# A change to a kernel

A Trainium2 kernel in raw Bass. Each change is traced through the code before it is run; then its result is given, and at the end why.

## The inputs

The reference program's inputs, by name, type and shape:

~~~text
L0_attn_x: float32 [2, 1024, 256]
L0_attn_Wq: float32 [256, 256]
L0_attn_Wk: float32 [256, 256]
L0_attn_Wv: float32 [256, 256]
L0_attn_Wo: float32 [256, 256]
L0_ffn_w_gate_up: float32 [2048, 256]
L0_ffn_w_down: float32 [256, 1024]
L1_attn_Wq: float32 [2048, 256]
L1_attn_Wk: float32 [512, 256]
L1_attn_Wv: float32 [512, 256]
L1_attn_Wo: float32 [256, 2048]
L1_attn_Wkc: float32 [32, 128]
L1_attn_Wgslc: float32 [16, 256]
L1_attn_Wgswa: float32 [16, 256]
L1_ffn_w_gate: float32 [1024, 256]
L1_ffn_w_up: float32 [1024, 256]
L1_ffn_w_down: float32 [256, 1024]
L2_attn_W_in: float32 [256, 4640]
L2_attn_b_in: float32 [4640]
L2_attn_conv_w: float32 [2560, 4]
L2_attn_conv_b: float32 [2560]
L2_attn_A_log: float32 [32]
L2_attn_D_param: float32 [32]
L2_attn_dt_bias: float32 [32]
L2_attn_norm_w: float32 [2048]
L2_attn_W_out: float32 [2048, 256]
L2_attn_b_out: float32 [256]
L2_attn_mup_vector: float32 [4640]
L2_ffn_w1: float32 [704, 256]
L2_ffn_w2: float32 [704, 256]
L2_ffn_w3: float32 [256, 704]
L3_attn_Ws: float32 [256, 32]
L3_attn_Wa: float32 [256, 32]
L3_attn_Wo: float32 [256, 256]
L3_attn_bo: float32 [256]
L3_ffn_router_w: float32 [256, 16]
L3_ffn_W1: float32 [16, 256, 512]
L3_ffn_W2: float32 [16, 512, 256]
~~~

## The kernel

This version passes the check below. Parts that the changes do not touch are left out, as marked.

~~~python
import numpy as np
from contextlib import ExitStack
import concourse.bass as bass
# ... lines 4 to 9 stand in the diff
T = 2048
NT = 16
# ... lines 12 to 17 stand in the diff
    def wait(self, tokens):
        for sem, value in tokens:
            if value > self.seen.get(id(sem), 0):
                self.seen[id(sem)] = value
                self.queue.append(lambda e, s=sem, v=value: e.wait_ge(s, v))
    def __call__(self, f, *tokens, mark=True):
        self.wait(flat(tokens))
        if not mark:
            self.queue.append(f)
            return None
        self.count += 1
        self.queue.append(lambda e, s=self.sem: f(e).then_inc(s, 1))
        return (self.sem, self.count)
    def last(self):
        return (self.sem, self.count)
def flat(tokens):
    for t in tokens:
        if t is None:
            continue
        if isinstance(t, list):
            yield from flat(t)
        else:
            yield t
class Ring:
    def __init__(self, bufs):
        self.bufs, self.free, self.at = bufs, [[] for _ in bufs], -1
    def take(self):
        self.at = (self.at + 1) % len(self.bufs)
        return self.at, self.bufs[self.at], self.free[self.at]
    def done(self, i, *tokens):
        self.free[i] = list(flat(tokens))
class Banks:
    def __init__(self, view, n):
        self.view, self.n, self.free, self.at = view, n, [[] for _ in range(n)], 0
    def take(self, two=True):
        w = 2 if two else 1
        self.at += self.at % w
        i = self.at % self.n
        self.at = i + w
        at = slice(i, i + w)
        return at, self.view[:, i * 512:(i + w) * 512], [self.free[j] for j in range(i, i + w)]
    def done(self, at, *tokens):
        for j in range(at.start, at.stop):
            self.free[j] = list(flat(tokens))
class K:
    def __init__(self, nc, ctx, ins, outs):
        self.nc, self.ins, self.outs = nc, ins, outs
        self.A = ctx.enter_context(nc.sbuf_tensor("arena", [128, END], F32))
        self.PS = ctx.enter_context(nc.psum_tensor("ps", [128, 8, 512], F32))
        mk = lambda n: ctx.enter_context(nc.semaphore(n))
        self.pe = Lane("pe", mk("s_pe"))
        self.act = Lane("act", mk("s_act"))
        self.dve = Lane("dve", mk("s_dve"))
        self.pool = Lane("pool", mk("s_pool"))
        self.sp = Lane("sp", mk("s_sp"))
# ... lines 73 to 78 stand in the diff
        v = self.A[:, at:at + n]
        if len(shape) == 2:
            v = v.rearrange("p (a b) -> p a b", a=shape[0])
        elif len(shape) == 3:
            v = v.rearrange("p (a b c) -> p a b c", a=shape[0], b=shape[1])
        return v
    def dma(self, name, out, in_, *tokens, lane=None):
        if name not in self.dsem:
            self.dsem[name] = [self.mk("d_" + name), 0]
        s = self.dsem[name]
        s[1] += 16
        (lane or self.sp)(lambda e, sem=s[0]: e.dma_start(out, in_).then_inc(sem, 16), *tokens, mark=False)
        return (s[0], s[1])
    def barrier(self):
        lanes = [self.pe, self.act, self.dve, self.pool]
        marks = [l.last() for l in lanes]
        for l in lanes + [self.sp]:
            l.wait(marks)
    def consts(self):
        pool, dve = self.pool, self.dve
        self.ident = self.sb(CONST0, 128)
        self.mask = self.sb(CONST0 + 128, 128)
        self.ones = self.sb(CONST0 + 256, 128)
        self.eps = self.sb(CONST0 + 384, 1)
        self.eps8 = self.sb(CONST0 + 385, 1)
        self.zero1 = self.sb(CONST0 + 386, 1)
        self.misc = CONST0 + 400
        t0 = pool(lambda e: e.memset(self.ident, 0.0))
        t1 = pool(lambda e: e.memset(self.mask, 0.0))
        pool(lambda e: e.memset(self.ones, 1.0))
        pool(lambda e: e.memset(self.eps, 1e-5))
        pool(lambda e: e.memset(self.zero1, 0.0))
        pool(lambda e: e.affine_select(out=self.ident, in_=self.ident, compare_op=ALU.not_equal, fill=1.0,
                                       base=0, pattern=[[-1, 128]], channel_multiplier=1), t0)
        t = pool(lambda e: e.affine_select(out=self.mask, in_=self.mask, compare_op=ALU.is_ge, fill=NEG,
# ... lines 114 to 125 stand in the diff
            t = dve(lambda e, i=i: e.bn_aggr(mv[:, i, :], st[:, i, :]), t)
        t = act(lambda e: e.activation(sd, mv[:, :, 1], ACT.Sqrt, bias=self.eps), t)
        trs = dve(lambda e: e.reciprocal(sd, sd), t)
        tl = []
        tm = self.dve.last()
        for i0 in range(0, NT, 4):
            pend = []
            (b0, p0, f0), (b1, p1, f1) = ps.take(), ps.take()
            for i in range(i0, i0 + 4):
                if XN is None:
                    k, xn, fr = tmp.take()
                else:
                    xn, fr = XN[:, i, :], []
                t = dve(lambda e, i=i, xn=xn: e.tensor_scalar(xn, X[:, i, :], mv[:, i, 0:1], sd[:, i:i + 1],
                                                              ALU.subtract, ALU.mult), trs, tm, fr)
                for c, (p, f) in enumerate(((p0, f0), (p1, f1))):
                    t2 = pe(lambda e, p=p, xn=xn, c=c, j=i - i0: e.transpose(
                        p[:, j * 128:j * 128 + 128], xn[:, c * 128:c * 128 + 128], self.ident), t, f)
                if XN is None:
                    tmp.done(k, t2)
            a = act(lambda e, p=p0, i0=i0: e.activation(XNT[:, 0, i0 * 128:i0 * 128 + 512], p, ACT.Copy), t2)
            b = dve(lambda e, p=p1, i0=i0: e.tensor_copy(XNT[:, 1, i0 * 128:i0 * 128 + 512], p), t2)
            ps.done(b0, a)
            ps.done(b1, b)
            tl += [a, b]
        return tl
    def flush(self):
        for f in self.later:
            f()
        self.later = []
    def proj(self, ps, lhsT, rhs, n, nk, *tokens):
        for k in range(nk):
            t = self.pe(lambda e, k=k, a=lhsT(k), b=rhs(k): e.matmul(ps, a, b, start=(k == 0), stop=(k == nk - 1)),
                        *tokens, mark=(k == nk - 1))
        return t
    def project_add(self, X, first, n, ring, lhsT, rhs, nk, *tokens):
        for i in range(0, n, 2):
            pi, p, pf = ring.take()
            for j in range(2):
                t = self.proj(p[:, j * 256:j * 256 + 256], lambda k: lhsT(i + j, k), rhs, 256, nk, pf, *tokens)
            x = X[:, first + i:first + i + 2, :]
            t2 = self.dve(lambda e, p=p, x=x: e.tensor_tensor(x, x, p.rearrange("p (a b) -> p a b", a=2), ALU.add), t)
            ring.done(pi, t2)
        return t
    def ffn(self, X, XNT, nf, wg, wu, wd, rows, gate, work, tw, out_scale=None):
        pe, act, dve = self.pe, self.act, self.dve
        g_r = Ring([self.PS[:, i, :] for i in (0, 1)])
        u_r = Ring([self.PS[:, i, :] for i in (2, 3)])
        d_r = Ring([self.PS[:, i, :] for i in (4, 5, 6, 7)])
        tmp = Ring([self.sb(work + 512 * i, 512) for i in range(3)])
        H = Ring([self.sb(work + 1536 + 512 * nf * i, nf, 512) for i in range(2)])
        def up(tt):
            hi, h, hf = H.take()
            done = []
            tok = slice(tt * 512, tt * 512 + 512)
            for f in range(nf):
                r = rows(f)
                gi, g, gf = g_r.take()
                ui, u, uf = u_r.take()
                tg = self.proj(g[:r, :], lambda k: wg(k, f), lambda k: XNT[:, k, tok], 512, 2, gf, tw)
                tu = self.proj(u[:r, :], lambda k: wu(k, f), lambda k: XNT[:, k, tok], 512, 2, uf, tw)
                ti, s, sf = tmp.take()
                ta = act(lambda e, s=s, g=g, r=r: e.activation(s[:r, :], g[:r, :], gate), tg, sf)
                g_r.done(gi, ta)
                td = dve(lambda e, s=s, u=u, r=r, f=f: e.tensor_tensor(h[:r, f, :], s[:r, :], u[:r, :], ALU.mult),
                         ta, tu, hf)
                u_r.done(ui, td)
                tmp.done(ti, td)
            return tt, hi, h, td
        def down(tt, hi, h, th):
            t = self.project_add(X, tt * 4, 4, d_r, lambda i, k: h[:rows(k), k, i * 128:i * 128 + 128],
                                 lambda k: wd(k)[:rows(k), :], nf, th, tw)
            H.done(hi, t)
        prev = None
        for tt in range(4):
            cur = up(tt)
            if prev:
                down(*prev)
            prev = cur
        down(*prev)
    def attend(self, units, nh, work, score, scale, pscale, pv, rings, npt=4, after=None):
        pe, act, dve, pool = self.pe, self.act, self.dve, self.pool
        s_r, t_r = rings
# ... lines 209 to 213 left out
        def scores(n, u, h):
            qt = u[-1]
# ... lines 216 to 218 left out
            for c in range(0, nk, 512):
                w = min(512, nk - c)
                t = pe(lambda e, c=c, w=w: e.matmul(s[:, c:c + w], q, k(c, c + w), start=True, stop=True), sf, tk,
                       mark=(c + 512 >= nk))
# ... lines 223 to 225 left out
            st = self.sb(small + (n % 2) * 32, 4, 8)
# ... lines 227 to 246 left out
        def blocks(n, u, tp):
            qt = u[-1]
            P = PB[n % 2]
            pts = {}
            def tr(j):
                ti, tp_, tf = t_r.take()
# ... lines 253 to 255 left out
                pi, PT, pf = PTr.take()
# ... lines 257 to 266 left out
            def mul(j):
                pi, PT, t2 = pts[j]
# ... lines 269 to 277 left out
        for n, u in enumerate(units):
            tp = []
# ... lines 280 to 300 left out
    def layer0(self, X, XNT):
        pe, act, dve, pool = self.pe, self.act, self.dve, self.pool
        I = self.ins
        Wq, Wa, Wb = (self.sb(WA0 + 1024 * i, 2, 512) for i in range(3))
        Wv = self.sb(WA0 + 3072, 2, 256)
        Wo = self.sb(WA0 + 4096, 4, 256)
        Tq, Tc, Ts = (self.sb(WA0 + 5120 + 1024 * i, 1024) for i in range(3))
        tmp = Ring([self.sb(WA0 + 8192 + 512 * i, 512) for i in range(2)])
        Wgu = self.sb(WF0, 2, 2048)
        Wd = self.sb(WF0 + 4096, 8, 256)
        tw = [self.dma("w_a", Wq, I["l0_wq"]), self.dma("w_a", Wa, I["l0_wa"]), self.dma("w_a", Wb, I["l0_wb"]),
# ... lines 312 to 315 left out
        self.barrier()
# ... lines 317 to 320 left out
        work = WK0 + 13312
        s_r = Banks(self.PS[:, 0:4, :].rearrange("p a b -> p (a b)"), 4)
        t_r = Ring([self.PS[:, i, :] for i in (4, 5, 6)])
        o_r = Ring([self.PS[:, 7, :]])
# ... lines 325 to 327 left out
        def make_qk(b, ht):
            free = state.get("qfree")
            done = []
            for tt in range(2):
                tok = slice(b * 1024 + tt * 512, b * 1024 + tt * 512 + 512)
                o = slice(tt * 512, tt * 512 + 512)
                W = slice(ht * 128, ht * 128 + 128)
                si, s, sf = s_r.take()
                ta = self.proj(s[:, 0:512], lambda k: Wa[:, k, W], lambda k: XNT[:, k, tok], 512, 2, sf, tw)
                tb = self.proj(s[:, 512:1024], lambda k: Wb[:, k, W], lambda k: XNT[:, k, tok], 512, 2, sf, tw)
                ti, tm, tf_ = tmp.take()
                t1 = dve(lambda e, s=s, o=o: e.tensor_tensor(Kt[:, o], s[:, 0:512], Tc[:, o], ALU.mult), ta, free)
                t2 = dve(lambda e, s=s, o=o, tm=tm: e.tensor_tensor(tm, s[:, 512:1024], Ts[:, o], ALU.mult), tb, tf_)
# ... lines 341 to 352 left out
        def make_v(b):
            for i in range(8):
                oi, o, of = t_r.take()
                tok = slice(b * 1024 + i * 128, b * 1024 + i * 128 + 128)
# ... lines 357 to 361 left out
        cur = {}
        def score(u, h):
            b, ht, qt = u
# ... lines 365 to 370 left out
        def pv(u, j, PT, t2):
            b, ht, qt = u
            if j == 0:
                cur["o"] = o_r.take()
            oi, o, of = cur["o"]
# ... lines 376 to 395 left out
        units = [(b, ht, qt) for b in range(2) for ht in range(4) for qt in range(8)]
        self.attend(units, 4, work, score, 1.0, lambda u, h: None, pv, (s_r, t_r), 3, after_score)
        self.barrier()
# ... lines 399 to 401 left out
        self.barrier()
    def layer1(self, X, XNT):
        pe, act, dve, pool = self.pe, self.act, self.dve, self.pool
        I = self.ins
        Wq = self.sb(WA0, 2, 2048)
        Wk, Wv = self.sb(WA0 + 4096, 2, 512), self.sb(WA0 + 5120, 2, 512)
        Wo = self.sb(WA0 + 6144, 16, 256)
        Tc, Ts = self.sb(WA0 + 10240, 1024), self.sb(WA0 + 11264, 1024)
        Wg = self.sb(WA0 + 12288, 2, 32)
        tmp = Ring([self.sb(EX0 + 512 * i, 512) for i in range(2)])
        Wgu = self.sb(WF0, 2, 2048)
        Wd = self.sb(WF0 + 4096, 8, 256)
        for dst, src in ((Wq, "l1_wq"), (Wk, "l1_wk"), (Wv, "l1_wv"), (Wo, "l1_wo"), (Tc, "l1_tc"), (Ts, "l1_ts"),
                         (Wg, "l1_wg")):
            tw = self.dma("w_a", dst, I[src])
# ... lines 417 to 419 left out
        self.barrier()
# ... lines 421 to 424 left out
        G = self.sb(WK0 + 13312, 16, 16)
        work = WK0 + 13568
        s_r = Banks(self.PS[:, 0:4, :].rearrange("p a b -> p (a b)"), 4)
        t_r = Ring([self.PS[:, i, :] for i in (4, 5, 6)])
        o_r = Ring([self.PS[:, 7, :]])
        state, cur = {}, {}
# ... lines 431 to 436 left out
        tg = dve(lambda e: e.tensor_tensor(G, sg[:, :, 0:16], sg[:, :, 16:32], ALU.add), t)
        state["sg"] = tg
        act.wait([tg])
        scale = float(np.float32(1.0) / np.sqrt(np.float32(128.0)))
        def rotate(W, dst, b, tt, *free):
# ... lines 442 to 448 left out
            t2 = dve(lambda e: e.tensor_tensor(tm[64:128, :], s[0:64, 0:512], Ts[0:64, o], ALU.mult), t, tf_)
# ... lines 450 to 506 left out
        units = [(b, g, qt) for b in range(2) for g in range(4) for qt in range(8)]
        self.attend(units, 4, work, score, 1.0,
                    lambda u, h: G[:, u[0] * 8 + u[2], u[1] * 4 + h:u[1] * 4 + h + 1], pv, (s_r, t_r), 3, after_score)
        self.barrier()
# ... lines 511 to 513 left out
        self.barrier()
    def layer2(self, X, XNT):
        pe, act, dve, pool = self.pe, self.act, self.dve, self.pool
        I = self.ins
# ... lines 518 to 531 left out
        for dst, src in ((Win, "l2_win"), (Wout, "l2_wout"), (vec, "l2_vec"), (dv, "l2_dt"), (bout, "l2_bout")):
# ... lines 533 to 539 left out
        self.barrier()
# ... lines 541 to 550 left out
        Y = self.sb(WK0 + 16400, 2, 1024)
# ... lines 552 to 565 left out
        W = [self.sb(WK0 + 512 * i, 16, 32) for i in range(6)]
# ... lines 567 to 574 left out
        te = act(lambda e: e.activation(W[2], W[1], ACT.Exp), t)
# ... lines 576 to 585 left out
        t2 = dve(lambda e: e.tensor_scalar(W[0], W[0], 0.0, None, ALU.max), tv)
# ... lines 587 to 607 left out
        self.barrier()
        def raw(col, tile, slot, b, *free):
            for tt in range(2):
                tok = slice(b * 1024 + tt * 512, b * 1024 + tt * 512 + 512)
# ... lines 612 to 646 left out
        def conv_x(b, g):
            XC = XCs[g % 2]
# ... lines 649 to 658 left out
        def prep(b, g, c4):
# ... lines 660 to 664 left out
            def load():
                q = slice(32 * gg, 32 * gg + 32)
                for r in range(4):
                    S_["crep"] = self.dma("crep%d" % c4, Crep[32 * r:32 * r + 32, w5], BC[q, ct, w5], S_["bc"],
                                          last.get(("crep", c4)))
                if c4 == 0:
                    gi, sg, gf = sel.take()
                    S_["sg"] = (gi, sg, pool(lambda e: e.tensor_copy(sg.rearrange("p (a b) -> p a b", a=4),
                        self.ident[:, 32 + 4 * g:36 + 4 * g].unsqueeze(2).broadcast_to([128, 4, 32])), gf))
# ... lines 674 to 682 left out
            def cp():
                gi, sg, tsg = S_["sg"]
# ... lines 685 to 709 left out
        def main(b, g, c4):
            XC = XCs[g % 2]
            bt, ct = g // 4, 2 + g // 4
            q = slice(32 * (g % 4), 32 * (g % 4) + 32)
            L = {}
# ... lines 715 to 718 left out
            def one(c):
                o = slice(c * 128, c * 128 + 128)
                di, bd, df = Bd.take()
# ... lines 722 to 727 left out
                tm = dve(lambda e: e.tensor_tensor(LT[:, :, c, :], LT[:, :, c, :],
# ... lines 729 to 731 left out
                if c < 7:
                    si, sp_, sf = sR.take()
                    for h in range(4):
                        tS = pe(lambda e, h=h: e.matmul(sp_[32 * h:32 * h + 32, :], bd[:, h, :],
                                XD[:, c, h * 64:h * 64 + 64], start=True, stop=True), tbd, S_["txd", c], sf,
                                mark=(h == 3))
# ... lines 738 to 741 left out
            def two(c):
# ... lines 743 to 757 left out
                if c < 7:
                    si, sp_, tS = L["s", c]
                    hi, hn, hf = Hb.take()
                    for h in range(4):
                        qq, cc = slice(32 * h, 32 * h + 32), slice(64 * h, 64 * h + 64)
                        if c == 0:
                            th = dve(lambda e, qq=qq, cc=cc: e.tensor_copy(hn[qq, cc], sp_[qq, :]), tS, hf)
                        else:
                            th = dve(lambda e, qq=qq, cc=cc: e.scalar_tensor_tensor(hn[qq, cc], hcur[0][qq, cc],
# ... lines 767 to 770 left out
            def gate(s):
                tile = 2 * g + s
                tok = slice(b * 1024 + c4 * 512, b * 1024 + c4 * 512 + 512)
# ... lines 774 to 781 left out
            def end(s):
# ... lines 783 to 785 left out
                yi, y, _ = L["y"][s]
                t1 = dve(lambda e: e.scalar_tensor_tensor(Y[:, s, w5], XC[:, s, w5], Dv[:, tile:tile + 1], y, ALU.mult,
                                                          ALU.add), L["t"], last.get(("y", c4)))
                yR.done(yi, t1)
                t2 = dve(lambda e: e.tensor_tensor(Y[:, s, w5], Y[:, s, w5], z, ALU.mult), t1, tz)
# ... lines 791 to 799 left out
        def final(b, g, c4):
            w5 = slice(c4 * 512, c4 * 512 + 512)
            L = {}
# ... lines 803 to 805 left out
            def var():
                ai, p, af = aR.take()
                for i in range(4):
                    for s in range(2):
                        qi, sq, tq = L["q", s]
                        t = pe(lambda e, i=i, s=s, sq=sq: e.matmul(p[:, 2 * i:2 * i + 2],
                               sq[:, i * 128:i * 128 + 128], self.ones[:, 0:2], start=(s == 0), stop=(s == 1)), tq, af)
# ... lines 813 to 815 left out
                t = dve(lambda e: e.tensor_scalar(r, p[:, 0:8], 1.0 / 256.0, 1e-5, ALU.mult, ALU.add), t, rf)
# ... lines 817 to 819 left out
            def out(i):
                ri, r, tr = L["r"]
                ai, p, af = aR.take()
                ty = [S_["fin", c4, 0], S_["fin", c4, 1]]
                for j in range(2):
                    c = c4 * 512 + (i + j) * 128
                    t = self.proj(p[:, j * 256:j * 256 + 256], lambda k: Y[:, k, c:c + 128],
                                  lambda k: Wout[:, 2 * g + k, :], 256, 2, af, ty)
                for j in range(2):
                    x = X[:, b * 8 + c4 * 4 + i + j, :]
                    t2 = dve(lambda e, x=x, j=j: e.scalar_tensor_tensor(x, p[:, j * 256:j * 256 + 256],
                             r[:, 2 * (i + j):2 * (i + j) + 1], x, ALU.mult, ALU.add), t, tr)
# ... lines 832 to 837 left out
        for n, (b, g, c4) in enumerate(halves):
            if (g, c4) == (0, 0):
                last["bc"] = [last.get(k) for k in (("main", 1), ("crep", 0), ("crep", 1))]
                conv_bc(b)
                if b == 0:
                    merge(conv_x(b, g))
                merge(prep(b, g, 0))
            nxt = halves[n + 1] if n + 1 < len(halves) else None
            lists = [main(b, g, c4)]
            if nxt and nxt != (1, 0, 0):
                lists.append(prep(*nxt))
            if c4 == 0 and n + 2 < len(halves):
                lists.append(conv_x(*halves[n + 2][:2]))
            if n:
                lists.append(final(*halves[n - 1]))
            merge(*lists)
        merge(final(*halves[-1]))
        self.barrier()
        st = self.sb(WK0, 8)
        tmp = self.sb(WK0 + 512, 1408)
        ps = Ring([self.PS[:, i, :] for i in (0, 1)])
        tf = self.dma("w_f", W3, I["l2_w3"])
        dve.wait([tf])
        for n, w in enumerate((W12[:, :, 0:704], W12[:, :, 704:1408], W3)):
            cols = 768 if n == 2 else 704
            axis = AX.XY
            t = dve(lambda e, n=n, w=w: e.tensor_reduce(st[:, n:n + 1], w, AX.XY, ALU.add, apply_absolute_value=True))
            pi, p, pf = ps.take()
            t = pe(lambda e, n=n, p=p: e.matmul(p[:, 0:1], self.ones, st[:, n:n + 1], start=True, stop=True), t, pf)
            t = dve(lambda e, p=p: e.tensor_scalar(st[:, 3:4], p[:, 0:1], 1.0 / 180224.0, 1e-8, ALU.mult, ALU.add), t)
            ps.done(pi, t)
            t1 = dve(lambda e: e.tensor_scalar(st[:, 4:5], st[:, 3:4], 0.5, None, ALU.mult), t)
            t2 = dve(lambda e: e.tensor_scalar(st[:, 5:6], st[:, 3:4], -0.5, None, ALU.mult), t)
            a, k = (6, 256) if n == 2 else (2, 704)
            tm = tmp[:, 0:1408] if n < 2 else self.sb(WK0 + 512, 1536)
            tm = tm.rearrange("p (a b) -> p a b", a=a)
            t = dve(lambda e, w=w, tm=tm: e.tensor_scalar(tm, w, st[:, 5:6], None, ALU.is_lt), t1, t2)
            t = dve(lambda e, w=w, tm=tm: e.scalar_tensor_tensor(w, w, st[:, 4:5], tm, ALU.is_gt, ALU.subtract), t)
        self.barrier()
        r = lambda f: 64 if f == 5 else 128
        self.ffn(X, XNT, 6, lambda k, f: W12[:, k, f * 128:f * 128 + r(f)],
                 lambda k, f: W12[:, k, 704 + f * 128:704 + f * 128 + r(f)], lambda k: W3[:, k, :],
                 r, ACT.Sigmoid, WK0, tf)
        self.barrier()
# ... lines 882 to 962 stand in the diff
                cur["o"] = o_r.take()
            oi, o, of = cur["o"]
            t = pe(lambda e: e.matmul(o[:, 0:256], PT, XN[:, b * 8 + j, :], start=(j == 0), stop=(j == qt)), t2, of)
            if j == qt:
                st = self.sb(self.misc + (qt % 2) * 32, 4, 8)
                ni, n, nf = nb.take()
                tr = dve(lambda e: e.reciprocal(st[:, 2, 0:1], st[:, 1, 0:1]), t)
                ta = dve(lambda e: e.tensor_scalar(n[:, 0:256], o[:, 0:256], st[:, 2, 0:1], None, ALU.mult), tr, nf)
                o_r.done(oi, ta)
                oi, o, of = o_r.take()
                for c in range(2):
                    tb = pe(lambda e, c=c, o=o: e.transpose(o[:, c * 128:c * 128 + 128], n[:, c * 128:c * 128 + 128],
                                                            self.ident), ta, of)
                tc = act(lambda e, o=o: e.activation(n[:, 256:512], o[:, 0:256], ACT.Copy), tb)
                o_r.done(oi, tc)
                oi, o, of = o_r.take()
                td = self.proj(o[:, 0:256], lambda k: n[:, 256 + k * 128:384 + k * 128], lambda k: Wo[:, k, :], 256, 2,
                               of, tc)
                nb.done(ni, td)
# ... lines 982 to 1034 stand in the diff
        block = ctx.enter_context(nc.Block())
        X = k.sb(X0, 16, 256)
        XNT = k.sb(XNT0, 2, 2048)
        tx = k.dma("x", X, ins["x"])
# ... lines 1039 to 1044 stand in the diff
        k.sp.wait([to])
        @block.sync
        def _(e):
            for f in k.sp.queue:
                f(e)
        @block.tensor
        def _(e):
            for f in k.pe.queue:
                f(e)
        @block.scalar
        def _(e):
            for f in k.act.queue:
                f(e)
        @block.vector
        def _(e):
            for f in k.dve.queue:
                f(e)
        @block.gpsimd
        def _(e):
            for f in k.pool.queue:
                f(e)
def kmajor(w):
    k, n = w.shape
    return np.ascontiguousarray(w.reshape(k // 128, 128, n).transpose(1, 0, 2))
def rope(n, d):
    inv = (np.float32(1.0) / np.power(np.float32(10000.0), np.arange(d // 2, dtype=np.float32) / np.float32(d // 2)))
    ang = np.arange(n, dtype=np.float32)[:, None] * inv.astype(np.float32)[None, :]
    return np.cos(ang).T.astype(np.float32), np.sin(ang).T.astype(np.float32)
def layout(i):
    a = {}
    a["x"] = np.ascontiguousarray(i["L0_attn_x"].reshape(16, 128, 256).transpose(1, 0, 2))
    h = np.arange(16)[:, None] * 16
    lo, hi = np.arange(8), np.arange(8, 16)
    iq = (h + np.concatenate([lo, hi, hi, lo])[None]).ravel()
    ia = (h + np.concatenate([lo, hi, lo, hi])[None]).ravel()
    ib = (h + np.concatenate([hi, lo, hi, lo])[None]).ravel()
    a["l0_wq"] = kmajor(i["L0_attn_Wq"].T[:, iq])
    a["l0_wa"] = kmajor(i["L0_attn_Wk"].T[:, ia])
    a["l0_wb"] = kmajor(i["L0_attn_Wk"].T[:, ib])
    a["l0_wv"] = kmajor(i["L0_attn_Wv"].T)
    wo = np.zeros((16, 32, 256), np.float32)
    wo[:, :16, :] = i["L0_attn_Wo"].T.reshape(16, 16, 256)
    a["l0_wo"] = kmajor(wo.reshape(512, 256))
    c, s = rope(1024, 16)
    q = np.float32(0.25)
    a["l0_tq"] = np.tile(np.concatenate([c, c, -s, s]) * q, (4, 1))
    a["l0_tc"] = np.tile(np.concatenate([c, c, c, c]), (4, 1))
    a["l0_ts"] = np.tile(np.concatenate([-s, s, -s, s]), (4, 1))
    a["l0_wgu"] = kmajor(i["L0_ffn_w_gate_up"].T)
    a["l0_wd"] = kmajor(i["L0_ffn_w_down"].T)
    a["l1_wq"] = kmajor(i["L1_attn_Wq"].T)
    a["l1_wk"] = kmajor(i["L1_attn_Wk"].T)
    a["l1_wv"] = kmajor(i["L1_attn_Wv"].T)
    a["l1_wo"] = kmajor(i["L1_attn_Wo"].T)
    a["l1_wg"] = kmajor(np.concatenate([i["L1_attn_Wgslc"].T, i["L1_attn_Wgswa"].T], axis=1))
    c, s = rope(1024, 128)
    a["l1_tc"] = np.concatenate([c, c])
    a["l1_ts"] = np.concatenate([s, -s])
    a["l1_wgu"] = kmajor(np.concatenate([i["L1_ffn_w_gate"].T, i["L1_ffn_w_up"].T], axis=1))
    a["l1_wd"] = kmajor(i["L1_ffn_w_down"].T)
    a["l2_win"] = kmajor(i["L2_attn_W_in"])
    a["l2_wout"] = kmajor(i["L2_attn_W_out"])
    col = lambda v, n: v.reshape(n, 128).T
    cw = i["L2_attn_conv_w"].reshape(20, 128, 4).transpose(1, 0, 2).reshape(128, 80)
    a["l2_vec"] = np.concatenate([col(i["L2_attn_mup_vector"][:4608], 36), col(i["L2_attn_b_in"][:4608], 36), cw,
                                  col(i["L2_attn_conv_b"], 20), col(np.repeat(i["L2_attn_D_param"], 64), 16),
                                  col(i["L2_attn_norm_w"], 16)], axis=1)
    a["l2_dt"] = np.broadcast_to(np.stack([i["L2_attn_b_in"][4608:], i["L2_attn_mup_vector"][4608:],
# ... lines 1113 to 1115 left out
    w3 = np.zeros((768, 256), np.float32)
# ... lines 1117 to 1125 left out
def kernel(**inputs):
# ... lines 1127 to 1131 left out
    ins = {k: nc.dram_tensor(k, v.shape, mybir.dt.from_np(v.dtype), kind="ExternalInput").ap()
# ... lines 1133 to 1137 left out
~~~

## The check

Each version is built for the chip and then run in the instruction-level simulator with its race detector on. The run must end, and the outputs must be finite and agree with the reference within bounds. A version can fail by a data race, a semaphore race, a deadlock, NaN or inf, wrong values, a read of memory that it has not written, or a refusal by the build. The simulator fills memory that was never written with NaN and refuses most reads of bytes that still belong to an earlier tile.

## Change 1, to the kernel above

~~~diff
--- before.py
+++ after.py
@@ -4,6 +4,7 @@
 from concourse import mybir
 F32 = mybir.dt.float32
 U32 = mybir.dt.uint32
+I32 = mybir.dt.int32
 ALU = mybir.AluOpType
 ACT = mybir.ActivationFunctionType
 AX = mybir.AxisListType
@@ -12,6 +13,8 @@
 D = 256
 NEG = -1.0e30
 X0, XNT0, CONST0, WA0, WF0, WK0, EX0, END = 0, 4096, 8192, 9216, 22528, 28672, 52000, 53200
+EW0 = END - 14 * 2048
+SLOTS = (2 * T + 16 * 127) // 128
 class Lane:
     def __init__(self, name, sem):
         self.name, self.sem, self.count, self.seen, self.queue = name, sem, 0, {}, []
@@ -73,6 +76,8 @@
         self.mk = mk
         self.dsem = {}
         self.later = []
+        self.xg = nc.dram_tensor("xg", (SLOTS * 128, 256), F32, kind="Internal").ap()
+        self.yg = nc.dram_tensor("yg", (SLOTS * 128, 256), F32, kind="Internal").ap()
     def sb(self, at, *shape):
         n = int(np.prod(shape))
         assert at + n <= END
@@ -114,12 +119,12 @@
                                            base=0, pattern=[[-1, 128]], channel_multiplier=1), t1)
         for l in (self.pe, self.act, self.dve, self.pool):
             l.wait([t])
-    def norm(self, X, XNT, XN=None):
+    def norm(self, X, XNT, XN=None, work=WK0):
         pe, act, dve = self.pe, self.act, self.dve
-        st = self.sb(WK0, 16, 6)
-        mv = self.sb(WK0 + 96, 16, 2)
-        sd = self.sb(WK0 + 128, 16)
-        tmp = Ring([self.sb(WK0 + 256 + 256 * i, 256) for i in range(4)])
+        st = self.sb(work, 16, 6)
+        mv = self.sb(work + 96, 16, 2)
+        sd = self.sb(work + 128, 16)
+        tmp = Ring([self.sb(work + 256 + 256 * i, 256) for i in range(4)])
         ps = Ring([self.PS[:, i, :] for i in range(8)])
         for i in range(NT):
             t = dve(lambda e, i=i: e.bn_stats(st[:, i, :], X[:, i, :]))
@@ -882,81 +887,139 @@
     def layer3(self, X, XNT):
         pe, act, dve, pool = self.pe, self.act, self.dve, self.pool
         I = self.ins
-        Wsa = self.sb(WA0, 2, 64)
-        Wo = self.sb(WA0 + 128, 2, 256)
-        bo = self.sb(WA0 + 640, 256)
-        Wr = self.sb(WA0 + 896, 2, 16)
-        XN = self.sb(WA0 + 1024, 16, 256)
-        QT, KT = self.sb(WA0 + 5120, 2048), self.sb(WA0 + 7168, 2048)
+        P0 = WA0
+        Wsa = self.sb(P0, 2, 64)
+        Wo = self.sb(P0 + 128, 2, 256)
+        bo = self.sb(P0 + 640, 256)
+        Wr = self.sb(P0 + 896, 2, 16)
+        XN = self.sb(P0 + 1024, 16, 256)
+        QT, KT = self.sb(P0 + 5120, 1024), self.sb(P0 + 6144, 1024)
+        AW = P0 + 7168
+        MW = AW + 3584
+        PR = self.sb(MW + 4352, 16, 2)
+        idx = self.sb(MW + 4384, 2, 16)
+        tcol = self.sb(MW + 4416, SLOTS)
+        assert MW + 4352 + 208 == EW0
         for dst, src in ((Wsa, "l3_wsa"), (Wo, "l3_wo"), (bo, "l3_bo"), (Wr, "l3_wr")):
             tw = self.dma("w_a", dst, I[src])
-        E1 = Ring([self.sb(WF0 + 2048 * i, 2, 512) for i in range(3)])
-        E2 = [self.sb(WF0 + 2048 * i + 1024, 4, 256) for i in range(3)]
-        te = {}
-        def load(e):
-            i, w1, free = E1.take()
-            self.dma(f"e{i}", w1, I["l3_w1"][:, e], free)
-            te[e] = (i, w1, E2[i], self.dma(f"e{i}", E2[i], I["l3_w2"][:, e], free))
-        for e in range(3):
+        te = []
+        def load(e, *tokens):
+            at = EW0 + 2048 * e if e < 14 else XNT0 + 2048 * (e - 14)
+            self.dma("exp", self.sb(at, 2, 512), I["l3_w1"][:, e], *tokens)
+            te[:] = [self.dma("exp", self.sb(at + 1024, 4, 256), I["l3_w2"][:, e], *tokens)]
+        self.barrier()
+        for e in range(14):
             load(e)
-        self.norm(X, XNT, XN)
+        self.norm(X, XNT, XN, AW)
         for i in range(NT):
             pool(lambda e, i=i: e.tensor_tensor(X[:, i, :], X[:, i, :], bo, ALU.add), tw, dve.last())
         self.barrier()
         s_r = Banks(self.PS[:, 0:4, :].rearrange("p a b -> p (a b)"), 4)
         t_r = Ring([self.PS[:, i, :] for i in (4, 5, 6)])
         o_r = Ring([self.PS[:, 7, :]])
-        LG = self.sb(WK0, 16, 16)
-        M8 = self.sb(WK0 + 256, 16, 8)
-        I8 = self.sb(WK0 + 384, 16, 8)
-        IF = self.sb(WK0 + 512, 16, 2)
-        PR = self.sb(WK0 + 544, 16, 2)
-        io = self.sb(WK0 + 576, 16)
-        C = self.sb(WK0 + 1024, 16, 16)
-        C2 = self.sb(WK0 + 1280, 16, 16)
+        w3 = [128, 16, 16]
+        LG, O1, O2, pre, cnt, cmp_ = (self.sb(MW + 256 * i, 16, 16) for i in range(6))
+        base = self.sb(MW + 1536, 17, 16)
+        M8 = self.sb(MW + 1808, 16, 8)
+        I8 = self.sb(MW + 1936, 16, 8)
+        IF = self.sb(MW + 2064, 16, 2)
+        io = self.sb(MW + 2096, 16)
+        io128 = self.sb(MW + 2112, 16)
+        io47 = self.sb(MW + 2128, SLOTS)
+        upper = self.sb(MW + 2176, 128)
+        ne, inc, st0 = (self.sb(MW + 2304 + 16 * i, 16) for i in range(3))
+        fidx = self.sb(MW + 2352, 2, 16)
+        ft, ft2 = self.sb(MW + 2384, SLOTS), self.sb(MW + 2432, SLOTS)
+        big = self.sb(MW + 2480, SLOTS, 16)
+        for dst, m, n in ((io, 1, 16), (io128, 128, 16), (io47, 1, SLOTS)):
+            pool(lambda e, dst=dst, m=m, n=n: e.iota(dst, pattern=[[m, n]], base=0, channel_multiplier=0,
+                                                     allow_small_or_imprecise_dtypes=True))
+        t = pool(lambda e: e.memset(upper, 1.0))
+        tio = pool(lambda e: e.affine_select(out=upper, in_=upper, compare_op=ALU.is_ge, fill=0.0, base=-1,
+                                             pattern=[[1, 128]], channel_multiplier=-1), t)
         oi, o, of = o_r.take()
         for i in range(NT):
             t = self.proj(o[:, i * 16:i * 16 + 16], lambda k: XNT[:, k, i * 128:i * 128 + 128], lambda k: Wr[:, k, :],
                           16, 2, of, tw)
-        t = dve(lambda e: e.tensor_copy(LG, o[:, 0:256].rearrange("p (a b) -> p a b", a=16)), t)
+        t = dve(lambda e, o=o: e.tensor_copy(LG, o[:, 0:256].rearrange("p (a b) -> p a b", a=16)), t)
         o_r.done(oi, t)
-        tio = pool(lambda e: e.iota(io, pattern=[[1, 16]], base=0, channel_multiplier=0,
-                                    allow_small_or_imprecise_dtypes=True))
         for i in range(NT):
             t1 = dve(lambda e, i=i: e.max(M8[:, i, :], LG[:, i, :]), t)
             t2 = dve(lambda e, i=i: e.max_index(I8[:, i, :].bitcast(U32), M8[:, i, :], LG[:, i, :]), t1)
         ti = dve(lambda e: e.tensor_copy(IF, I8[:, :, 0:2].bitcast(U32)), t2)
+        iob = io.unsqueeze(1).broadcast_to(w3)
+        for n, c in enumerate((O1, O2)):
+            t = dve(lambda e, n=n, c=c: e.tensor_tensor(c, iob, IF[:, :, n:n + 1].broadcast_to(w3), ALU.is_equal),
+                    ti, tio)
+        tO = dve(lambda e: e.tensor_tensor(LG, O1, O2, ALU.add), t)
+        both = LG.rearrange("p a b -> p (a b)")
+        oi, o, of = o_r.take()
+        t = pe(lambda e, o=o: e.matmul(o[:, 0:256], upper, both, start=True, stop=True), tO, tio, of)
+        t = pe(lambda e, o=o: e.matmul(o[:, 256:512], self.ones, both, start=True, stop=True))
+        t = dve(lambda e, o=o: e.tensor_copy(pre, o[:, 0:256].rearrange("p (a b) -> p a b", a=16)), t)
+        t = dve(lambda e, o=o: e.tensor_copy(cnt, o[:, 256:512].rearrange("p (a b) -> p a b", a=16)), t)
+        o_r.done(oi, t)
+        t = dve(lambda e: e.memset(base[:, 0, :], 0.0), t)
+        for i in range(NT):
+            t = dve(lambda e, i=i: e.tensor_tensor(base[:, i + 1, :], base[:, i, :], cnt[:, i, :], ALU.add), t)
+        t = dve(lambda e: e.tensor_tensor(cmp_, base[:, 16, :].unsqueeze(2).broadcast_to(w3),
+                                          io128.unsqueeze(1).broadcast_to(w3), ALU.is_gt), t)
+        t = dve(lambda e: e.tensor_reduce(ne, cmp_, AX.X, ALU.add), t)
+        t = dve(lambda e: e.tensor_tensor_scan(inc, self.ones[:, 0:16], ne, 0.0, ALU.mult, ALU.add), t)
+        tn = t
+        t = dve(lambda e: e.tensor_tensor(st0, inc, ne, ALU.subtract), t)
+        t = dve(lambda e: e.tensor_scalar(st0, st0, 128.0, None, ALU.mult), t)
+        t = dve(lambda e: e.tensor_tensor(pre, pre, base[:, 0:16, :], ALU.add), t)
+        t = dve(lambda e: e.tensor_tensor(pre, pre, st0.unsqueeze(1).broadcast_to(w3), ALU.add), t)
+        for n, c in enumerate((O1, O2)):
+            t2 = dve(lambda e, c=c: e.tensor_tensor(c, c, pre, ALU.mult), t)
+            t2 = dve(lambda e, n=n, c=c: e.tensor_reduce(fidx[:, n, :], c, AX.X, ALU.add), t2)
+        tidx = dve(lambda e: e.tensor_copy(idx.bitcast(U32), fidx), t2)
+        w47 = [128, SLOTS, 16]
+        t = dve(lambda e: e.tensor_tensor(big, io47.unsqueeze(2).broadcast_to(w47),
+                                          inc.unsqueeze(1).broadcast_to(w47), ALU.is_ge), tn)
+        t = dve(lambda e: e.tensor_reduce(ft, big, AX.X, ALU.add), t)
+        t = dve(lambda e: e.tensor_scalar(ft, ft, 15.0, None, ALU.min), t)
+        t = dve(lambda e: e.tensor_scalar(ft2, ft, 13.5, float(XNT0 - EW0 - 28672), ALU.is_ge, ALU.mult), t)
+        t = dve(lambda e: e.tensor_scalar(ft, ft, 2048.0, float(EW0), ALU.mult, ALU.add), t)
+        t = dve(lambda e: e.tensor_tensor(ft, ft, ft2, ALU.add), t)
+        tcl = dve(lambda e: e.tensor_copy(tcol.bitcast(I32), ft), t)
         t = dve(lambda e: e.tensor_tensor(PR[:, :, 1], M8[:, :, 1], M8[:, :, 0], ALU.subtract), t1)
         tx = act(lambda e: e.activation(PR[:, :, 1], PR[:, :, 1], ACT.Exp), t)
         t = dve(lambda e: e.tensor_scalar(PR[:, :, 0], PR[:, :, 1], 1.0, None, ALU.add), tx)
         t = dve(lambda e: e.reciprocal(PR[:, :, 0], PR[:, :, 0]), t)
         tp = dve(lambda e: e.tensor_tensor(PR[:, :, 1], PR[:, :, 1], PR[:, :, 0], ALU.mult), t)
-        w3 = [128, 16, 16]
-        iob = io.unsqueeze(1).broadcast_to(w3)
-        tt_ = []
-        for n, c in enumerate((C, C2)):
-            t = dve(lambda e, n=n, c=c: e.tensor_tensor(c, iob, IF[:, :, n:n + 1].broadcast_to(w3), ALU.is_equal),
-                    ti, tio)
-            t = dve(lambda e, n=n, c=c: e.tensor_tensor(c, c, PR[:, :, n:n + 1].broadcast_to(w3), ALU.mult), t, tp)
-            tt_.append(t)
-        tC = dve(lambda e: e.tensor_tensor(C, C, C2, ALU.add), tt_)
+        row = lambda n, i: bass.IndirectOffsetOnAxis(ap=idx[:, n, i:i + 1].bitcast(U32), axis=0)
+        for i in range(NT):
+            for n in range(2):
+                tsc = self.indirect("scatter", self.xg, row(n, i), XN[:, i, :], None, tidx, self.tclear)
         tq = []
         for tt in range(4):
             si, s, sf = s_r.take()
             k5 = slice(tt * 512, tt * 512 + 512)
             t = self.proj(s[0:64, 0:512], lambda k: Wsa[:, k, :], lambda k: XNT[:, k, k5], 512, 2, sf)
-            t1 = act(lambda e, s=s, k5=k5: e.activation(QT[0:32, k5], s[0:32, 0:512], ACT.Copy), t)
-            t2 = act(lambda e, s=s, k5=k5: e.activation(KT[0:32, k5], s[32:64, 0:512], ACT.Copy,
-                                                        scale=float(np.float32(1.0 / np.sqrt(32)))), t)
+            r = slice(32 * (tt // 2), 32 * (tt // 2) + 32)
+            kb = slice((tt % 2) * 512, (tt % 2) * 512 + 512)
+            t1 = act(lambda e, s=s, r=r, kb=kb: e.activation(QT[r, kb], s[0:32, 0:512], ACT.Copy), t)
+            t2 = act(lambda e, s=s, r=r, kb=kb: e.activation(KT[r, kb], s[32:64, 0:512], ACT.Copy,
+                                                             scale=float(np.float32(1.0 / np.sqrt(32)))), t)
             s_r.done(si, t2)
             tq.append(t2)
-        work = WK0 + 2048
-        nb = Ring([self.sb(WK0 + 8192 + 512 * i, 512) for i in range(2)])
+        load(14, t)
+        load(15, t)
+        nb = Ring([self.sb(AW + 2560 + 512 * i, 512) for i in range(2)])
+        YT = self.sb(EW0, 2, 16, 256)
         cur = {}
+        tg = {}
+        def combine(i):
+            t = None
+            for n in range(2):
+                t = dve(lambda e, n=n: e.scalar_tensor_tensor(X[:, i, :], YT[:, n, i, :], PR[:, i, n:n + 1],
+                                                              X[:, i, :], ALU.mult, ALU.add), tg[i], t, tp)
         def score(u, h):
             b, qt = u
-            o = b * 1024
-            return (QT[0:32, o + qt * 128:o + qt * 128 + 128], lambda c0, c1: KT[0:32, o + c0:o + c1], tq)
+            r = slice(32 * b, 32 * b + 32)
+            return QT[r, qt * 128:qt * 128 + 128], lambda c0, c1: KT[r, c0:c1], tq
         def pv(u, j, PT, t2):
             b, qt = u
             if j == 0:
@@ -982,53 +1045,107 @@
                 x = X[:, b * 8 + qt, :]
                 tf = dve(lambda e, o=o: e.tensor_tensor(x, x, o[:, 0:256], ALU.add), td)
                 o_r.done(oi, tf)
+                if b == 1 and qt >= 4:
+                    for i in range(4 * qt - 16, 4 * qt - 12):
+                        combine(i)
             return t
-        units = [(b, qt) for b in range(2) for qt in range(8)]
-        self.attend(units, 1, work, score, 1.0, None, pv, (s_r, t_r), 4)
-        self.barrier()
-        self.experts(X, XNT, C, te, load, E1)
-    def experts(self, X, XNT, C, te, load, E1):
+        self.attend([(0, qt) for qt in range(8)], 1, AW, score, 1.0, None, pv, (s_r, t_r), 4)
+        self.barrier()
+        ty = self.experts(MW, tcol, [tcl, te], tsc)
+        self.barrier()
+        for i in range(NT):
+            for n in range(2):
+                tg[i] = self.indirect("gather", YT[:, n, i, :], None, self.yg, row(n, i), ty)
+        self.attend([(1, qt) for qt in range(8)], 1, AW, score, 1.0, None, pv, (s_r, t_r), 4)
+    def indirect(self, name, out, oo, in_, io, *tokens):
+        if name not in self.dsem:
+            self.dsem[name] = [self.mk("d_" + name), 0]
+        s = self.dsem[name]
+        s[1] += 16
+        self.pool(lambda e, sem=s[0]: e.indirect_dma_start(out, oo, in_, io).then_inc(sem, 16), *tokens, mark=False)
+        return (s[0], s[1])
+    def clear(self):
+        zero = self.sb(CONST0 + 784, 128)
+        t = self.pool(lambda e: e.memset(zero, 0.0))
+        n = SLOTS * 2
+        return self.dma("clear", self.xg.rearrange("(p a) (b c) -> p (a b) c", p=128, c=128),
+                        zero.unsqueeze(1).broadcast_to([128, n, 128]), t)
+    def experts(self, at, tcol, tw, tsc):
         pe, act, dve = self.pe, self.act, self.dve
-        g_r = Ring([self.PS[:, i, :] for i in range(4)])
-        d_r = Ring([self.PS[:, i, :] for i in range(4, 8)])
-        H = Ring([self.sb(WK0 + 2048 + 2048 * i, 4, 512) for i in range(3)])
-        def up(e_, tt):
-            i, w1, w2, tw = te[e_]
-            hi, h, hf = H.take()
-            tok = slice(tt * 512, tt * 512 + 512)
-            ta = []
-            for f in range(4):
-                gi, g, gf = g_r.take()
-                t = self.proj(g, lambda k: w1[:, k, f * 128:f * 128 + 128], lambda k: XNT[:, k, tok], 512, 2, gf, tw)
-                t = act(lambda e, g=g, f=f: e.activation(h[:, f, :], g, ACT.Silu), t, hf)
-                g_r.done(gi, t)
-                ta.append(t)
-            return e_, tt, hi, h, ta
-        def down(e_, tt, hi, h, ta):
-            i, w1, w2, tw = te[e_]
-            for j in range(0, 4, 2):
-                di, d, df = d_r.take()
-                for m in range(2):
-                    t = self.proj(d[:, m * 256:m * 256 + 256],
-                                  lambda k: h[:, k, (j + m) * 128:(j + m) * 128 + 128], lambda k: w2[:, k, :], 256, 4,
-                                  df, ta)
-                for m in range(2):
-                    x = tt * 4 + j + m
-                    t2 = dve(lambda e, d=d, m=m, x=x: e.scalar_tensor_tensor(X[:, x, :], d[:, m * 256:m * 256 + 256],
-                             C[:, x, e_:e_ + 1], X[:, x, :], ALU.mult, ALU.add), t)
-                d_r.done(di, t2)
-            H.done(hi, t)
-            if tt == 3 and e_ + 3 < 16:
-                E1.done(i, t)
-                load(e_ + 3)
-        prev = None
-        for e_ in range(16):
-            for tt in range(4):
-                cur = up(e_, tt)
-                if prev:
-                    down(*prev)
-                prev = cur
-        down(*prev)
+        G = Ring([self.sb(at + 256 * i, 256) for i in range(3)])
+        XT = Ring([self.sb(at + 768 + 256 * i, 256) for i in range(3)])
+        H = Ring([self.sb(at + 1536 + 512 * i, 512) for i in range(2)])
+        HT = Ring([self.sb(at + 2560 + 512 * i, 512) for i in range(2)])
+        Y = Ring([self.sb(at + 3584 + 256 * i, 256) for i in range(3)])
+        x_r, g_r, h_r, y_r = (Ring([self.PS[:, i, :] for i in (j, j + 1)]) for j in (0, 2, 4, 6))
+        tiles = [{} for _ in range(SLOTS)]
+        col = {}
+        out = [None] * 3
+        def fetch(s):
+            d = tiles[s]
+            d["gi"], d["g"], free = G.take()
+            d["tg"] = self.dma(f"xg{d['gi']}", d["g"], self.xg[s * 128:s * 128 + 128, :], tsc, free)
+        def turn_x(s):
+            d = tiles[s]
+            pi, p, pf = x_r.take()
+            for k in range(2):
+                t = pe(lambda e, k=k: e.transpose(p[:, k * 128:k * 128 + 128], d["g"][:, k * 128:k * 128 + 128],
+                                                  self.ident), d["tg"], pf, mark=(k == 1))
+            G.done(d["gi"], t)
+            d["xi"], d["xt"], free = XT.take()
+            d["tx"] = dve(lambda e: e.tensor_copy(d["xt"], p[:, 0:256]), t, free)
+            x_r.done(pi, d["tx"])
+            if s + 3 < SLOTS:
+                fetch(s + 3)
+        def pick(e, s):
+            col[s] = e.value_load(tcol[0:1, s:s + 1].bitcast(I32), min_val=XNT0, max_val=EW0 + 13 * 2048)
+        def up(s):
+            d = tiles[s]
+            pi, p, pf = g_r.take()
+            pe(lambda e: pick(e, s), tw, mark=False)
+            for k in range(2):
+                t = pe(lambda e, k=k: e.matmul(p, d["xt"][:, k * 128:k * 128 + 128],
+                                               self.A[:, bass.ds(col[s] + k * 512, 512)], start=(k == 0),
+                                               stop=(k == 1)), d["tx"], pf, mark=(k == 1))
+            XT.done(d["xi"], t)
+            d["hi"], d["h"], free = H.take()
+            d["th"] = act(lambda e: e.activation(d["h"], p, ACT.Silu), t, free)
+            g_r.done(pi, d["th"])
+        def turn_h(s):
+            d = tiles[s]
+            pi, p, pf = h_r.take()
+            for k in range(4):
+                t = pe(lambda e, k=k: e.transpose(p[:, k * 128:k * 128 + 128], d["h"][:, k * 128:k * 128 + 128],
+                                                  self.ident), d["th"], pf, mark=(k == 3))
+            H.done(d["hi"], t)
+            d["ti"], d["ht"], free = HT.take()
+            d["tt"] = dve(lambda e: e.tensor_copy(d["ht"], p), t, free)
+            h_r.done(pi, d["tt"])
+        def down(s):
+            d = tiles[s]
+            pi, p, pf = y_r.take()
+            for k in range(4):
+                t = pe(lambda e, k=k: e.matmul(p[:, 0:256], d["ht"][:, k * 128:k * 128 + 128],
+                                               self.A[:, bass.ds(col[s] + 1024 + k * 256, 256)], start=(k == 0),
+                                               stop=(k == 3)), d["tt"], pf, mark=(k == 3))
+            HT.done(d["ti"], t)
+            yi, y, free = Y.take()
+            t = act(lambda e: e.activation(y, p[:, 0:256], ACT.Copy), t, free)
+            y_r.done(pi, t)
+            out[yi] = self.dma(f"yg{yi}", self.yg[s * 128:s * 128 + 128, :], y, t)
+            Y.done(yi, out[yi])
+        for s in range(3):
+            fetch(s)
+        for n in range(-2, SLOTS + 1):
+            if n + 2 < SLOTS:
+                turn_x(n + 2)
+            if 0 <= n + 1 < SLOTS:
+                up(n + 1)
+            if 0 <= n < SLOTS:
+                turn_h(n)
+            if n >= 1:
+                down(n - 1)
+        return out
 def build(nc, ins, outs, first=0, layers=4):
     with ExitStack() as ctx:
         k = K(nc, ctx, ins, outs)
@@ -1039,6 +1156,8 @@
         k.consts()
         k.dve.wait([tx])
         for n in range(first, layers):
+            if n == max(first, 1):
+                k.tclear = k.clear()
             (k.layer0, k.layer1, k.layer2, k.layer3)[n](X, XNT)
         k.barrier()
         to = k.dma("out", outs["out"], X)
~~~

### Trace

1. The hunks in order.
   - Constants: `EW0 = 53200 - 28672 = 24528`; `SLOTS = 6128 // 128 = 47`; `I32`.
   - `K.__init__`: DRAM `xg`, `yg`, each 6016 x 256.
   - `norm`: gains a `work` base.
   - `layer3`: new arena map; 14 experts at `EW0`, two at `XNT0`; one semaphore `d_exp`; routing arithmetic in `MW`; scatters on `d_scatter`; batch 1 of Q/K on partitions 32-63.
   - `pv`: calls `combine`. The attention splits in two around `experts`, with gathers on `d_gather` into `YT`.
   - `experts`: rewritten over 47 slots, PSUM pairs 0-1, 2-3, 4-5, 6-7, with register addresses.
   - `build`: `clear` before layer 1.

2. Do the arena pieces overlap? `QT` is 14336-15360 and `KT` runs to 16384. `AW = 16384`, `MW = 19968`, `PR` 24320-24352, `idx` to 24384, `tcol` to 24431, below 24528. The routing scratch ends at `MW + 2480 + 752 = MW + 3232`. The expert rings are G 768, XT 768, H 1024, HT 1024, Y 768, which sum to 4352, exactly the start of `PR`. `EW0 + 14*2048 = 53200 = END`. `nb` is `AW+2560` to `AW+3584`, ending at `MW`. The lines sizing the buffers of `attend` (209 to 213) are left out, so the first 2560 words of `AW` stay unverified, as does any use of `CONST0 + 784`.

3. Do the expert loads overwrite live data? The barrier precedes the 14 loads. `load(14, t)` and `load(15, t)` cover 4096-8192, exactly `XNT`. Their `t` is the last Q/K projection, after the router on PE, so every read of `XNT` has finished. `te[:]` then holds `d_exp` at 16*32 = 512, the full total, and `[tcl, te]` waits for that.

4. Are the routing values right? `upper` keeps 1 where column - partition - 1 >= 0, so the matmul gives the count over smaller partitions. The ones matmul gives chunk counts. `base[i+1] = base[i] + cnt[i]`, waiting on `t` each trip, for i = 0, 8 and 15. `cmp_` counts multiples 0, 128, ... below the total, which is the ceiling of total/128. The scan makes it inclusive, and `st0` is the exclusive sum times 128. A token's two experts differ, so all 4096 destinations are distinct. The worst tile count is floor(47.875) = 47.

5. Do those operands have writers and waits? `tio` is the final pool count and covers all three iotas and `upper`. `LG` is rewritten under `tO`, whose predecessor passed `ti` and the last `max_index`. `o` is bound with `o=o`. The two matmuls in bank 7 use columns 0-255 and 256-511 with no open accumulation, and the copies wait for the later one. `idx` waits for the second reduction. These links close.

6. Slot to address: e = 0 gives 24528; e = 13 gives 51152; e = 14 gives 53200 + (4096 - 24528 - 28672) = 4096; e = 15 gives 6144. Unused slots are clamped to 15. The `value_load` limits are 4096 and 51152, and the furthest read ends at 51152 + 1024 + 1024 = 53200. Whether 47 loads exhaust the registers is not shown.

7. Is padding unwritten? `clear` views 6016 x 256 as 128 x 94 x 128, which is all of `xg`. The scatters wait on `self.tclear` and `tidx`, and `fetch` waits on `tsc`, 32*16 = 512, the total for scatters. Every `xg` row is therefore finite, and 47 stores fill every `yg` row.

8. Expert rings by hand. At n = -2 `turn_x(0)` runs, then `fetch(3)` with G slot 0 freed by PE. At n = 10: `turn_x(12)` takes XT slot 0, freed by `up(9)`; `up(11)` takes H slot 1, freed by `turn_h(9)`; `turn_h(10)` takes HT slot 0, freed by `down(8)`; `down(9)` follows. At n = 47 only `down(46)` runs. `pick` precedes its matmuls in the PE queue, and `tw` precedes `pick`. Y slots carry separate semaphores, and the last three tokens are the final value of each.

9. Batch 1 operands: `QT[32:64]` and `KT[32:64]` start on the same row group, are 32 partitions high, and are written by ScalarE from PSUM under `tq`. Both matmul operands agree.

10. After `experts`, the barrier orders the PE weight reads before the gathers overwrite `EW0` to `EW0+8192`. The gathers wait on `ty` for `yg`. Is `combine` ordered after `X` changes? At qt = 7, `tf` writes `X[:, 15]`, then `combine(12)` starts. Its second op waits for its first, a later DVE count than `tf`, so `combine(15)` follows `tf`. `combine(12)` itself touches another row, written at batch 1, qt = 4.

11. Are the gather waits exact? All 32 gathers are issued on one queue with one semaphore, and `tg[i]` is 32*(i+1). At qt = 4, `combine(0)` waits for 32 while all 32 DMAs may be outstanding. The Trainium skill's DMA page states that two DMAs in flight sharing one semaphore can satisfy an intermediate wait early, since engines finish independently. On hardware that is a real hole; only `tg[15]` = 512 is a full total.

12. Does the check's detector treat that as a fault? Layer 0 of the passing code builds `tw = [self.dma("w_a", Wq...), self.dma("w_a", Wa...), ...]`, and `Lane.wait` emits a wait for each increasing value, 16 then 32, with several DMAs in flight. The printed part shows that shape, though lines 312 to 315 are left out. There the later waits cover the data; in `combine(0)` they do not. The precedent softens the suspicion on the semaphore side but does not remove it. In the run, `combine(0)` comes after four query tiles of attention, long after the gathers are issued, so finite correct values are likely.

13. Scatters: 32 unordered writes into `xg` at distinct rows. A detector working by actual addresses finds no overlap; the printed lines do not settle how it sees an indirect destination.

14. Weighing. Layout, routing, rings and reuse close with exact counts. The riskiest new access is the read of `YT` by `combine`, covered only by cumulative counts on `d_gather` from one pool queue. If it is refused, the first report would be a semaphore race. The intermediate `w_a` waits of the passing kernel tilt the forecast toward a pass, with a substantial margin for the gathers.

Verdict before the run: it passes the check (chance of passing: 62 in 100).

### Result

The version failed with a semaphore race.

~~~text
SemaphoreRace: DVE (I-26900) waits for semaphore $119 d_gather >= 32, which can be met by Pool (I-28494) (incremented it to 16), Pool (I-28497) (incremented it to 32) and also by Pool (I-28584) (incremented it to 496), Pool (I-28587) (incremented it to 512): on hardware the wait may pass after either.
~~~

## Trying a fix

Step 11 found this: `combine(0)` puts `tg[0]`, the DVE wait `d_gather >= 32`, while Pool's later gathers raise the same semaphore up to 496 and 512. The wait must count every gather in flight; `tg[NT - 1]`, the full 512, does so without a new semaphore.

~~~diff
--- before.py
+++ after.py
@@ -1016,5 +1016,5 @@
             for n in range(2):
                 t = dve(lambda e, n=n: e.scalar_tensor_tensor(X[:, i, :], YT[:, n, i, :], PR[:, i, n:n + 1],
-                                                              X[:, i, :], ALU.mult, ALU.add), tg[i], t, tp)
+                                                              X[:, i, :], ALU.mult, ALU.add), tg[NT - 1], t, tp)
         def score(u, h):
             b, qt = u
~~~

All 32 gathers are traced before the second attention, so `tg[NT - 1]` exists when `combine` is built and no increment lies beyond its 512. Every gather is issued on Pool after `ty`, without needing DVE's combine, so no deadlock is visible. The scatter and expert waits already use full totals. What remains is a fault the first one hid, in the tail or in the values, which seems less likely. Chance of passing: 86 in 100.

The patched version passed the check.

The run confirms that one wait for 512 in `combine` removes the race and that the outputs pass; it was not run on a chip. The patch cures the fault. It gives up a start of `combine(0)` before the last gathers land. "The wait must count every gather in flight" is too strong: semaphores for smaller groups, each awaited at its full total, would also order the reads.

## Why change 1 failed

The rule is on the Trainium skill's DMA page: a DMA's 16 engine completions arrive independently, so with several DMAs in flight on one semaphore an intermediate value does not say which bytes have landed. Before the change `experts` added each product to `X` straight from PSUM, behind a PE token, and no gather fed it.

A chip could compute wrong values: the same page reports partitions of a freshly landed chunk still read stale in such a case. Here `combine(0)` could add old expert-weight bytes from `YT`, which overlays `EW0`. No run on a chip shows this.

The trace in hindsight. The forecast before the first run was wrong, though step 11 held the cause. Step 12 talked it away. It leaned on the several `w_a` tokens of the passing code and conceded that "the later waits cover the data; in `combine(0)` they do not", then treated the precedent as softening anyway. The partial count in `combine(0)` was the answer: it consumes data on that count alone, while in `layer1` `tw` keeps only the last token. In `layer0` the list of `w_a` tokens is opened, but lines 312 to 315, which follow, are left out. So the printed code does not show which waits the list gives, and the intermediate `w_a` waits of steps 12 and 14 are no evidence for a pass.

Step 12 also reasoned that attention gives the gathers time to land. Elapsed time is no ordering, and the message names increments that can meet the wait, however late they are expected. The patched version changes only which count is awaited, and it passed.

Step 10's ordering claim for `combine(12)` concerns `X` only and does not bear on the fault.

To carry over. When one semaphore collects several DMAs in flight, look at each wait that guards their data for increments that it did not count. Such an increment is safe if it is ordered after the wait, or after the increments that the wait counted. If it is ordered after neither, the wait is a fault, whatever work separates issue from use; here a wait for the full total left no such increment.
